# A change to a kernel

A Trainium2 kernel in raw Bass. Each change is traced through the code before it is run; then its result is given, and at the end why.

## The inputs

From the reference program:

~~~python
kernel_name = 'mk_decoder_preln_d1_seqx_r8_5bb291'
~~~

The reference program's inputs, by name, type and shape:

~~~text
x: float32 [8, 256, 128]
ctx_1024: float32 [8, 256, 128]
L0_attn_norm_w: float32 [128]
L0_attn_Wq: float32 [128, 1024]
L0_attn_Wkv: float32 [128, 2048]
L0_attn_Wout: float32 [1024, 128]
L0_attn_Wg: float32 [128, 16]
L0_ffn_Wg: float32 [128, 12]
L0_ffn_Wup: float32 [12, 128, 512]
L0_ffn_bup: float32 [12, 512]
L0_ffn_Wdown: float32 [12, 512, 128]
L0_ffn_bdown: float32 [12, 128]
~~~

## The kernel

This version passes the check below. Parts that the changes do not touch are left out, as marked.

~~~python
from contextlib import ExitStack
import numpy as np
import concourse.bass as bass
from concourse import mybir
F32 = mybir.dt.float32
F32R = mybir.dt.float32r
BF16 = mybir.dt.bfloat16
I32 = mybir.dt.int32
ALU = mybir.AluOpType
ACT = mybir.ActivationFunctionType
AX = mybir.AxisListType
P = 128
B, S, D = 8, 256, 128
T = S // P
NT = B * T
H, DH = 16, 64
PAIRS = H // 2
BLOCKS = 3
RH, RD = 16, 8
HALF = RH * RD * RD // 2
E, HID, TOPK = 12, 512, 3
HC = HID // P
N = B * S
SLOTS = 256
HALVES = SLOTS // P
TILES = (N * TOPK + E * (SLOTS - 1)) // SLOTS
EARLY = -(-((B - 2) * S * TOPK - E * (SLOTS - 1)) // SLOTS)
LATE = TILES - EARLY
DEPTH = 6
ROUNDS = -(-LATE // DEPTH)
CAP = N + SLOTS
PAD = S + SLOTS
ROWS = E * CAP + SLOTS
ROW = D + 2
SKIP = 1 << 20
FOUT = 4
SCALE = DH ** -0.5
NEG = -3.0e38
FOUND = 3.0e38
LN_EPS = 1e-5
RMS_EPS = float(np.finfo(np.float32).eps)
MAGIC = float(0x5F3759DF)
MAX8 = 8
LGW = E + MAX8
def retention_tables():
    half = RD // 2
    base = (np.arange(0, RD, 2, dtype=np.float32) + np.float32(0.4 * RD)) / np.float32(1.4 * RD)
    pos = np.arange(S, dtype=np.float32)
    scale = base[None, :] ** (pos / np.float32(512.0))[:, None]
    inv = np.float32(1.0) / np.float32(10000.0) ** (np.arange(half, dtype=np.float32) / np.float32(half))
    angle = pos[:, None] * inv[None, :]
    gamma = np.float32(1.0) - np.exp(np.linspace(np.log(1 / 32), np.log(1 / 512), RH)).astype(np.float32)
    decay = gamma.astype(np.float64)[None, :] ** np.arange(S)[:, None]
    sign = np.tile([-1.0, 1.0], half)
    out = []
    for s, g in ((scale, decay), (1.0 / scale, 1.0 / decay)):
        for f, w in ((np.cos(angle), np.ones(RD)), (np.sin(angle), sign)):
            t = np.repeat(f.astype(np.float64) * s, 2, axis=1) * w
            out.append((g[:, :, None] * t[:, None, :]).reshape(S, RH * RD))
    return np.stack(out).reshape(4, T, P, D).transpose(2, 0, 1, 3).astype(np.float32).copy()
def bc(ap, dim, n):
    shape = list(ap.shape)
    return ap.unsqueeze(dim).broadcast_to(shape[:dim] + [n] + shape[dim:])
def decoder(nc, x, ctx, norm_w, wq, wkv, wout, wg, f_wg, f_wup, f_bup, f_wdown, f_bdown, tables, out):
    with ExitStack() as stack:
        def sb(name, shape, dt=F32):
            return stack.enter_context(nc.sbuf_tensor(name, shape, dt))
        def bank(name):
            return stack.enter_context(nc.psum_tensor(name, [P, 512], F32))
        def sem(name):
            return stack.enter_context(nc.semaphore(name))
        x_all = sb("x_all", [P, NT, D])
        wq_sb = sb("wq_sb", [P, H * DH])
        wkv_sb = sb("wkv_sb", [P, 2 * H * DH])
        wout_sb = sb("wout_sb", [P, PAIRS, D])
        wg_sb = sb("wg_sb", [P, H])
        fwg_sb = sb("fwg_sb", [P, E])
        normw_sb = sb("normw_sb", [P, 1])
        tab = sb("tab", [P, 4, T, D])
        bup_sb = sb("bup_sb", [P, E, HC])
        bup_rows = sb("bup_rows", [E * HC, P])
        wqk_hi = sb("wqk_hi", [P, 2, H * DH], F32R)
        wqk_lo = sb("wqk_lo", [P, 2, H * DH], F32R)
        wv_hi = sb("wv_hi", [P, H * DH], F32R)
        wv_lo = sb("wv_lo", [P, H * DH], F32R)
        xT_hi = sb("xT_hi", [P, S], F32R)
        xT_lo = sb("xT_lo", [P, S], F32R)
        xN = sb("xN", [P, S])
        xN_hi = sb("xN_hi", [P, S], F32R)
        xN_lo = sb("xN_lo", [P, S], F32R)
        qk = sb("qk", [P, 2, S])
        ident = sb("ident", [P, P])
        ident16 = sb("ident16", [P, P], BF16)
        mask16 = sb("mask16", [P, 2, P], BF16)
        tri = sb("tri", [P, P])
        ones = sb("ones", [P, P])
        tri_r = sb("tri_r", [P, P], F32R)
        ones_r = sb("ones_r", [P, P], F32R)
        st6 = sb("st6", [P, NT, 6])
        mv = sb("mv", [P, NT, 2])
        rs1 = sb("rs1", [P, NT])
        ms = sb("ms", [P, NT])
        nwt = sb("nwt", [P, NT])
        nwa = sb("nwa", [P, NT])
        nwy = sb("nwy", [P, NT])
        xrn = sb("xrn", [P, T, D])
        gexp = sb("gexp", [P, T, H])
        gate1 = sb("gate1", [P, T, H])
        gate = sb("gate", [P, T, H])
        v_sb = sb("v_sb", [P, T, H, DH])
        nmx = sb("nmx", [P, 2, 2, 2])
        p_sb = sb("p_sb", [P, 2, 2, BLOCKS * P])
        pT = sb("pT", [P, 2, 2, (BLOCKS + 1) * P])
        total = sb("total", [P, 2, T, 2])
        rr = sb("rr", [P, T, 2])
        rg = sb("rg", [P, 2, T, P])
        oT = sb("oT", [P, PAIRS, T, P])
        x1b = sb("x1b", [P, T, D])
        x2b = sb("x2b", [P, T, D])
        bst = sb("bst", [P, T, 6])
        bmv = sb("bmv", [P, T, 2])
        brs = sb("brs", [P, T])
        brs3 = sb("brs3", [P, T])
        xn2 = sb("xn2", [P, T, D])
        xc3 = sb("xc3", [P, T, D])
        xn3 = sb("xn3", [P, T, D])
        xn3T = sb("xn3T", [P, S])
        ctx_b = sb("ctx_b", [P, T, D])
        kq1 = sb("kq1", [P, T, D])
        kq2 = sb("kq2", [P, T, D])
        kt = sb("kt", [P, T, D])
        qt = sb("qt", [P, T, D])
        kv = sb("kv", [P, T, 2, HALF])
        sum4 = sb("sum4", [P, HALF // RD, 4])
        sum2 = sb("sum2", [P, HALF // RD, 2])
        prod = sb("prod", [P, 2, HALF])
        ret = sb("ret", [P, T, D])
        lg = sb("lg", [P, T, LGW])
        top = sb("top", [P, T, MAX8])
        pick = sb("pick", [P, T, MAX8])
        rep = sb("rep", [P, T, LGW])
        hit = sb("hit", [P, T, E])
        dl = sb("dl", [P, T, E])
        el = sb("el", [P, T, E])
        es = sb("es", [P, T])
        er = sb("er", [P, T])
        hit16 = sb("hit16", [P, T, E], BF16)
        tri16 = sb("tri16", [P, P], BF16)
        ones16 = sb("ones16", [P, P], BF16)
        hw = sb("hw", [P, T, E])
        cwb = sb("cwb", [P, T, E])
        region = sb("region", [P, E])
        filled = sb("filled", [P, E])
        place = sb("place", [P, T, E])
        slot1 = sb("slot1", [P, T, E])
        last3 = sb("last3", [P, T, MAX8])
        same = sb("same", [P, T, TOPK, E])
        samew = sb("samew", [P, T, TOPK, E])
        slot_i = sb("slot_i", [P, T, TOPK], I32)
        result_row = sb("result_row", [P, T, TOPK], I32)
        packed = sb("packed", [P, T, TOPK, ROW])
        padding = sb("padding", [P, PAD // P, ROW])
        count = sb("count", [P, E])
        steps256 = sb("steps256", [P, N // SLOTS])
        more = sb("more", [P, E, N // SLOTS])
        tiles_of = sb("tiles_of", [P, E])
        upto = sb("upto", [P, E, E])
        uptot = sb("uptot", [P, E, E])
        ends = sb("ends", [P, E])
        tau = sb("tau", [P, ROUNDS * DEPTH])
        real = sb("real", [P, ROUNDS * DEPTH])
        held = sb("held", [P, DEPTH])
        landed = sb("landed", [P, DEPTH], I32)
        past = sb("past", [P, LATE, E])
        moved = sb("moved", [P, LATE, E])
        eid = sb("eid", [P, LATE])
        rows = sb("rows", [P, LATE])
        whole = sb("whole", [P, E])
        begun = sb("begun", [P, E])
        ahead = sb("ahead", [P, E])
        used = sb("used", [P, E])
        base = sb("base", [P, E + 1])
        jump = sb("jump", [P, E])
        tau256 = sb("tau256", [P, LATE])
        first_plan = sb("first_plan", [P, 2, EARLY], I32)
        plan = sb("plan", [P, 2, LATE], I32)
        pad_row = sb("pad_row", [P, E], I32)
        wup_sb = sb("wup_sb", [P, DEPTH, HID])
        wdn_sb = sb("wdn_sb", [P, DEPTH, HC, D])
        row_i = sb("row_i", [P, DEPTH, HALVES], I32)
        weight = sb("weight", [P, DEPTH, HALVES])
        bdn_sb = sb("bdn_sb", [P, E, D])
        xg = sb("xg", [P, DEPTH, HALVES, ROW])
        wup_hi = sb("wup_hi", [P, 2, HID], F32R)
        wup_lo = sb("wup_lo", [P, 2, HID], F32R)
        xgT_hi = sb("xgT_hi", [P, 2, SLOTS], F32R)
        xgT_lo = sb("xgT_lo", [P, 2, SLOTS], F32R)
        with nc.sbuf_tensor("kv_hi", [P, T, 2, HALF], F32R) as kv_hi, nc.sbuf_tensor("kv_lo", [P, T, 2, HALF], F32R) as kv_lo:
            pass
        hT = sb("hT", [P, 2, HC, SLOTS])
        y_in = sb("y_in", [P, TOPK * FOUT * D])
        y_sb = sb("y_sb", [P, DEPTH, HALVES, D])
        y3 = [a[:, 0:TOPK * FOUT * D].rearrange("p (k n d) -> p k n d", k=TOPK, n=FOUT) for a in (
            wkv_sb, y_in,
            p_sb[:, :, :, :].rearrange("p a h k -> p (a h k)"), pT[:, :, :, :].rearrange("p a h k -> p (a h k)"))]
        kv_last = wkv_sb[:, :].rearrange("p (t a n) -> p t a n", t=T, a=2)
        spare = sb("spare", [P, 1])
        spare_p = sb("spare_p", [P, 3 + T * TOPK])
        sc = stack.enter_context(nc.psum_tensor("sc", [P, 3, 512], F32))
        zb = bank("zb")
        tb = [bank("tb_a"), bank("tb_b")]
        ob = bank("ob")
        xb = bank("xb")
        ffn_up = [[sc[:, 0, :], sc[:, 2, :]], tb]
        ffn_T = sc[:, 1, :]
        def state_bank(b, half):
            return ob if b == B - 1 and half else xb
        def ffn_out(n):
            return ob if n > 1 and n % 2 == 0 else zb
        FIRST, OTHERS = slice(0, P), slice(P, H * DH)
        LAST_CHAIN = 3
        def score_bank(w, h):
            return 1 if h else 2 * w
        def score_place(w, h):
            return score_bank(w, h) - w
        ld_x, ld_xs, ld_wq, ld_wk, ld_wv, ld_wo, ld_n, ld_g, ld_tab, ld_bd, ld_ctx, stored = (
            sem(n) for n in ("ld_x", "ld_xs", "ld_wq", "ld_wk", "ld_wv", "ld_wo", "ld_n", "ld_g", "ld_tab", "ld_bd", "ld_ctx", "stored"))
        ld_e = [sem(f"ld_e{u}") for u in range(DEPTH)]
        ld_d = [sem(f"ld_d{u}") for u in range(DEPTH)]
        scattered = [sem(f"scattered{u}") for u in range(DEPTH)]
        dispatched, padded, ld_y = sem("dispatched"), sem("padded"), [sem(f"ld_y{c}") for c in range(NT // FOUT)]
        consts = sem("consts")
        consts_v = sem("consts_v")
        tables_ready = sem("tables_ready")
        pe_bup, a_bup, a_wqk = sem("pe_bup"), sem("a_bup"), sem("a_wqk")
        stat1 = sem("stat1")
        pe_S, pe_T, pe_PV, pe_Z, pe_XT, pe_G, pe_V, pe_OUT, pe_RET, pe_XN, pe_LG = (
            sem(n) for n in ("pe_S", "pe_T", "pe_PV", "pe_Z", "pe_XT", "pe_G", "pe_V", "pe_OUT",
                             "pe_RET", "pe_XN", "pe_LG"))
        v_nm, v_split, v_xlo, v_rg, v_norm, v_V, v_x1, v_x2, v_xn2, v_ret, v_xc3, v_xn3, v_lg, v_dl, v_xrn, v_chain = (
            sem(n) for n in ("v_nm", "v_split", "v_xlo", "v_rg", "v_norm", "v_V", "v_x1", "v_x2", "v_xn2", "v_ret", "v_xc3", "v_xn3",
                             "v_lg", "v_dl", "v_xrn", "v_chain"))
        a_P, a_PA, a_qk, a_hi_wv, a_PT, a_V, a_xT, a_xN, a_ge, a_xn3T, a_el = (
            sem(n) for n in ("a_P", "a_PA", "a_qk", "a_hi_wv", "a_PT", "a_V", "a_xT", "a_xN", "a_ge", "a_xn3T", "a_el"))
        a_kv, v_kv = sem("a_kv"), sem("v_kv")
        p_kv, p_q, p_sum, p_ret, p_pack, p_keep, p_cell, p_chain = (
            sem(n) for n in ("p_kv", "p_q", "p_sum", "p_ret", "p_pack", "p_keep", "p_cell", "p_chain"))
        pe_CNT, v_hit, v_filled, v_slot, v_pad, v_first, v_plan, v_fin = (sem(n) for n in ("pe_CNT", "v_hit", "v_filled", "v_slot", "v_pad", "v_first", "v_plan", "v_fin"))
        f_row = sem("f_row")
        f_T, f_hi, f_w, f_xg, f_up, f_gelu, f_dn, f_y, f_out = (
            sem(n) for n in ("f_T", "f_hi", "f_w", "f_xg", "f_up", "f_gelu", "f_dn", "f_y", "f_out"))
        xs = nc.dram_tensor("tokens_by_expert", (ROWS, ROW), F32, kind="Internal").ap()
        ys = nc.dram_tensor("results_by_token", (TOPK * N, D), F32, kind="Internal").ap()
        def at(b, per, k):
            if isinstance(b, tuple):
                return b[0] * per + (b[1] * per + k)
            return b * per + k
        def wait(eng, s, value):
            if not isinstance(value, int) or value > 0:
                eng.wait_ge(s, value)
        def back(b):
            return (b[0], b[1] - 1) if isinstance(b, tuple) else b - 1
        def after(b):
            return (b[0], b[1] + 1) if isinstance(b, tuple) else b + 1
        def tile_of(b, t):
            return (b[0] * T + (b[1] * T + t)) if isinstance(b, tuple) else b * T + t
        def lagged(cur, prev, s, lag):
            b = cur if s >= lag else prev
            if b is None:
                return None
            return b, (s - lag) % PAIRS
        block = stack.enter_context(nc.Block())
        @block.sync
        def _(sp):
            x_v = x.rearrange("b (t p) d -> p (b t) d", p=P)
            sp.dma_start(x_all[:, 0:T, :], x_v[:, 0:T, :]).then_inc(ld_x, 16)
            sp.dma_start(wkv_sb[:, 0:H * DH], wkv[:, 0:H * DH]).then_inc(ld_wk, 16)
            sp.dma_start(wkv_sb[:, H * DH:], wkv[:, H * DH:]).then_inc(ld_wv, 16)
            sp.dma_start(x_all[:, T:NT, :], x_v[:, T:NT, :]).then_inc(ld_xs, 16)
            sp.dma_start(tab[:, :, :, :], tables).then_inc(ld_tab, 16)
            sp.dma_start(ctx_b[:, :, :], ctx[0].rearrange("(t p) d -> p t d", p=P)).then_inc(ld_ctx, 16)
            sp.dma_start(wout_sb[:, :, :], wout.rearrange("(c p) d -> p c d", p=P)).then_inc(ld_wo, 16)
            sp.dma_start(fwg_sb[:, :], f_wg).then_inc(ld_wo, 16)
            sp.dma_start(bup_rows[:, :], f_bup.rearrange("e (c p) -> (e c) p", p=P)).then_inc(ld_wo, 16)
            sp.dma_start(bdn_sb[:, :, :], f_bdown.rearrange("(a e) d -> a e d", a=1).broadcast_to([P, E, D])).then_inc(ld_bd, 16)
            ctx_v = ctx.rearrange("b (t p) d -> b p t d", p=P)
            with sp.Fori(0, B - 1) as i:
                sp.wait_ge(p_kv, at((i, 1), T, 0))
                sp.dma_start(ctx_b[:, :, :], ctx_v[bass.ds(i + 1, 1)].rearrange("a p t d -> p (a t) d")).then_inc(ld_ctx, 16)
            dn_v = f_wdown.rearrange("e (c p) d -> e p c d", p=P)
            def load(n, table, k):
                u = n % DEPTH
                if n >= DEPTH:
                    sp.wait_ge(f_row, n - DEPTH + 1)
                r = sp.value_load(table[0:1, 0, k:k + 1], min_val=0, max_val=E * CAP)
                e = sp.value_load(table[0:1, 1, k:k + 1], min_val=0, max_val=E - 1)
                sp.dma_start(wup_sb[:, u, :], f_wup[bass.ds(e, 1)].rearrange("a p n -> p (a n)")).then_inc(ld_e[u], 16)
                if n == 0:
                    sp.wait_ge(dispatched, (1 + (B - 2) * T * TOPK) * 16)
                if n == EARLY:
                    sp.wait_ge(dispatched, (1 + B * T * TOPK) * 16)
                sp.dma_start(xg[:, u, :, :], xs[bass.ds(r, SLOTS), :].rearrange("(a p) w -> p a w", p=P)).then_inc(ld_e[u], 16)
                if n >= DEPTH:
                    sp.wait_ge(f_dn, n - DEPTH + 1)
                sp.dma_start(wdn_sb[:, u, :, :], dn_v[bass.ds(e, 1)].rearrange("a p c d -> p (a c) d")).then_inc(ld_d[u], 16)
            sp.wait_ge(v_first, 1)
            for n in range(DEPTH):
                load(n, first_plan, n)
            sp.wait_ge(v_pad, 1)
            with sp.Fori(0, E) as i:
                r = sp.value_load(pad_row[0:1, bass.ds(i, 1)], min_val=0, max_val=E * CAP - PAD)
                sp.dma_start(xs[bass.ds(r, PAD), :].rearrange("(a p) w -> p a w", p=P), padding[:, :, :]).then_inc(padded, 16)
            for n in range(DEPTH, EARLY):
                load(n, first_plan, n)
            sp.wait_ge(v_plan, 1)
            for n in range(EARLY, TILES):
                load(n, plan, n - EARLY)
            sp.wait_ge(v_plan, 2)
            reached = [sp.value_load(landed[0:1, j:j + 1], min_val=HALVES * 16,
                                     max_val=len(range((EARLY + j) % DEPTH, TILES, DEPTH)) * HALVES * 16) for j in range(DEPTH)]
            for j in range(DEPTH):
                sp.wait_ge(scattered[(EARLY + j) % DEPTH], reached[j])
            y_v = ys.rearrange("(k n p) d -> p k n d", k=TOPK, p=P)
            for c in range(NT // FOUT):
                for k in range(TOPK):
                    n = slice(c * FOUT, (c + 1) * FOUT)
                    sp.dma_start(y3[c][:, k, :, :], y_v[:, k, n, :]).then_inc(ld_y[c], 16)
            out_v = out.rearrange("b (t p) d -> p (b t) d", p=P)
            for c in range(NT // FOUT):
                n = slice(c * FOUT, (c + 1) * FOUT)
                sp.wait_ge(f_out, c + 1)
                sp.dma_start(out_v[:, n, :], x_all[:, n, :]).then_inc(stored, 16)
            sp.wait_ge(stored, 16 * (NT // FOUT))
            for u in range(DEPTH):
                sp.wait_ge(scattered[u], len(range(u, TILES, DEPTH)) * HALVES * 16)
        @block.gpsimd
        def _(pool):
            pool.memset(ident[:, :], 0.0).then_inc(p_chain, 1)
            pool.wait_ge(p_chain, 1)
            pool.affine_select(out=ident[:, :], in_=ident[:, :], compare_op=ALU.not_equal, fill=1.0, base=0,
                               pattern=[[-1, P]], channel_multiplier=1).then_inc(consts, 1)
            pool.memset(ident16[:, :], 0.0).then_inc(p_chain, 1)
            pool.memset(mask16[:, :, :], 0.0).then_inc(p_chain, 1)
            pool.memset(tri[:, :], 1.0).then_inc(p_chain, 1)
            pool.memset(tri16[:, :], 1.0).then_inc(p_chain, 1)
            pool.memset(upto[:, :, :], 1.0).then_inc(p_chain, 1)
            pool.wait_ge(p_chain, 6)
            pool.affine_select(out=ident16[:, :], in_=ident16[:, :], compare_op=ALU.not_equal, fill=1.0, base=0,
                               pattern=[[-1, P]], channel_multiplier=1).then_inc(consts, 1)
            pool.affine_select(out=mask16[:, :, :], in_=mask16[:, :, :], compare_op=ALU.is_ge, fill=NEG, base=0,
                               pattern=[[0, 2], [-1, P]], channel_multiplier=1).then_inc(consts, 1)
            for m in (tri, tri16):
                pool.affine_select(out=m[:, :], in_=m[:, :], compare_op=ALU.is_ge, fill=0.0, base=0,
                                   pattern=[[1, P]], channel_multiplier=-1).then_inc(consts, 1)
            exact = dict(allow_small_or_imprecise_dtypes=True)
            pool.iota(region[:, :], [[CAP, E]], base=0, channel_multiplier=0, **exact).then_inc(tables_ready, 1)
            pool.iota(steps256[:, :], [[SLOTS, N // SLOTS]], base=0, channel_multiplier=0, **exact).then_inc(tables_ready, 1)
            pool.iota(tau256[:, :], [[SLOTS, LATE]], base=0, channel_multiplier=0, **exact).then_inc(tables_ready, 1)
            pool.iota(tau[:, :], [[1, ROUNDS * DEPTH]], base=0, channel_multiplier=0, **exact).then_inc(tables_ready, 1)
            pool.iota(result_row[:, :, :], [[P, T], [N, TOPK]], base=0, channel_multiplier=1).then_inc(tables_ready, 1)
            pool.memset(padding[:, :, 0:D], 0.0)
            pool.memset(padding[:, :, D + 1:ROW], 0.0).then_inc(tables_ready, 1)
            pool.iota(padding[:, :, D:D + 1].bitcast(I32), [[0, PAD // P], [0, 1]], base=SKIP, channel_multiplier=0).then_inc(tables_ready, 1)
            pool.affine_select(out=upto[:, :, :], in_=upto[:, :, :], compare_op=ALU.is_ge, fill=0.0, base=0,
                               pattern=[[1, E], [-1, E]], channel_multiplier=0).then_inc(tables_ready, 1)
            pool.wait_ge(tables_ready, 7)
            pool.dma_start(xs[E * CAP:ROWS, :].rearrange("(a p) w -> p a w", p=P), padding[:, 0:SLOTS // P, :]).then_inc(dispatched, 16)
            pool.memset(spare_p[:, :], 0.0).then_inc(p_cell, 1)
            pool.wait_ge(ld_tab, 16)
            pool.wait_ge(v_split, 5)
            LINKS = 3 + 1 + 3
            BASE = 6
            def rotate(b, link0, src, dst, which):
                c, s = tab[:, 2 * which], tab[:, 2 * which + 1]
                def pairs(a):
                    return a.rearrange("p t (n two) -> p t n two", two=2)
                pool.tensor_tensor(kq1[:, :, :], src[:, :, :], c, ALU.mult).then_inc(p_chain, 1)
                for a, o in ((0, 1), (1, 0)):
                    pool.tensor_tensor(pairs(kq2[:, :, :])[:, :, :, a], pairs(src[:, :, :])[:, :, :, o],
                                       pairs(s)[:, :, :, a], ALU.mult).then_inc(p_chain, 1)
                pool.wait_ge(p_chain, at(b, LINKS, BASE + link0 + 3))
                return pool.tensor_tensor(dst[:, :, :], kq1[:, :, :], kq2[:, :, :], ALU.add)
            def keys(b, at_b, link0):
                pool.wait_ge(ld_ctx, at(b, 16, 16))
                rotate(at_b, link0, ctx_b, kt, 1).then_inc(p_chain, 1)
            def outer(b):
                wait(pool, pe_RET, at(b, 4, 0))
                keys(b, b, 0)
                pool.wait_ge(p_chain, at(b, LINKS, BASE + 4))
                for t in range(T):
                    products(t, kv).then_inc(p_kv, 1)
            def products(t, into):
                k = kt[:, t, :].rearrange("p (h d) -> p h d", h=RH)
                v = ctx_b[:, t, :].rearrange("p (h e) -> p h e", h=RH)
                o = into[:, t, :, :].rearrange("p a (h d e) -> p (a h) d e", d=RD, e=RD)
                return pool.tensor_tensor(o, bc(k, 3, RD), bc(v, 2, RD), ALU.mult)
            def retained(b, t):
                for half in range(2):
                    pool.wait_ge(v_ret, at(b, 4, 2 * t + half + 1))
                    n = 2 * (2 * t + half)
                    q4, q2 = sum4[:, :, :], sum2[:, :, :]
                    pr = prod[:, half, :].rearrange("p (n d) -> p n d", d=RD)
                    pool.tensor_tensor(q4, pr[:, :, 0:4], pr[:, :, 4:8], ALU.add).then_inc(p_sum, 1)
                    pool.wait_ge(p_sum, at(b, 8, n + 1))
                    pool.tensor_tensor(q2, q4[:, :, 0:2], q4[:, :, 2:4], ALU.add).then_inc(p_sum, 1)
                    pool.wait_ge(p_sum, at(b, 8, n + 2))
                    pool.tensor_tensor(ret[:, t, half * 64:(half + 1) * 64], q2[:, :, 0], q2[:, :, 1], ALU.add).then_inc(p_ret, 1)
            def queries(b, link0=4):
                if b == B - 2:
                    pool.wait_ge(p_chain, at(b, LINKS, BASE + link0))
                pool.wait_ge(v_xn2, at(b, 1, 1))
                rotate(b, link0, xn2, qt, 0).then_inc(p_q, 1)
            def carry(n):
                return pool.tensor_tensor(spare_p[:, n:n + 1], tri[:, 0:1], tri[:, 0:1], ALU.mult)
            def pack(b):
                pool.wait_ge(v_xn3, at(b, 1, 1))
                wait(pool, dispatched, at(b, 16 * T * TOPK, 16))
                carry(0)
                for t in range(T):
                    ins = pool.tensor_copy(packed[:, t, :, 0:D], bc(xn3[:, t, :], 1, TOPK))
                ins.then_inc(p_pack, 1)
            def send(b, n):
                t, k = divmod(n, TOPK)
                pool.indirect_dma_start(
                    out=xs, out_offset=bass.IndirectOffsetOnAxis(ap=slot_i[:, t, k:k + 1], axis=0),
                    in_=packed[:, t, k, :], in_offset=None).then_inc(dispatched, 16)
            def begin(b):
                if b == B - 1:
                    pool.wait_ge(padded, E * 16)
                pool.wait_ge(v_slot, at(b, 1, 1))
                pool.wait_ge(p_pack, at(b, 1, 1))
                carry(1)
            def dispatch(b, pace=None):
                begin(b)
                for n in range(T * TOPK):
                    if pace is not None and n:
                        pace(n)
                        carry(3 + n)
                    send(b, n)
            def keep(b):
                pool.wait_ge(v_x2, at(b, 1, 1))
                carry(2)
                pool.tensor_copy(x_all[:, bass.ds(tile_of(b, 0), T), :], x2b[:, :, :]).then_inc(p_keep, 1)
            outer(0)
            with pool.Fori(0, B - 2) as i:
                queries((i, 0))
                for t in range(T):
                    retained((i, 0), t)
                keep((i, 0))
                pack((i, 0))
                outer((i, 1))
                def pace(n):
                    cur = (i, 2)
                    if n in (1, 4):
                        pool.wait_ge(v_nm, at(cur, PAIRS, 3 + n // 4))
                    if n in (2, 5):
                        pool.wait_ge(a_P, at(cur, PAIRS, 3 + n // 4))
                    if n == 3:
                        pool.wait_ge(v_norm, at(cur, PAIRS, 1))
                dispatch((i, 0), pace)
            keys(B - 1, B - 2, 4)
            queries(B - 2, 8)
            retained(B - 2, 0)
            for t in range(T):
                products(t, kv_last).then_inc(p_kv, 1)
            retained(B - 2, 1)
            keep(B - 2)
            pack(B - 2)
            def scatter(n):
                u = n % DEPTH
                pool.wait_ge(p_cell, n + 1)
                pool.wait_ge(f_y, n + 1)
                carry(3).then_inc(p_cell, 1)
                for a in range(HALVES):
                    pool.indirect_dma_start(
                        out=ys, out_offset=bass.IndirectOffsetOnAxis(ap=row_i[:, u, a:a + 1], axis=0),
                        in_=y_sb[:, u, a, :], in_offset=None,
                        bounds_check=TOPK * N - 1, oob_is_err=False).then_inc(scattered[u], 16)
            begin(B - 2)
            for n in range(3):
                send(B - 2, n)
            queries(B - 1)
            send(B - 2, 3)
            retained(B - 1, 0)
            scatter(0)
            send(B - 2, 4)
            keep(B - 1)
            send(B - 2, 5)
            scatter(1)
            pack(B - 1)
            dispatch(B - 1)
            for n in range(2, TILES):
                scatter(n)
        @block.scalar
        def _(act):
            act.dma_start(wq_sb[:, :], wq).then_inc(ld_wq, 16)
            act.dma_start(normw_sb[:, :], norm_w.rearrange("(p a) -> p a", a=1)).then_inc(ld_n, 16)
            act.dma_start(wg_sb[:, :], wg).then_inc(ld_g, 16)
            def high_q(c):
                act.activation(wqk_hi[:, 0, c], wq_sb[:, c], ACT.Copy, scale=SCALE).then_inc(a_wqk, 1)
            def high_k(c):
                act.activation(wqk_hi[:, 1, c], wkv_sb[:, c], ACT.Copy).then_inc(a_wqk, 1)
            def xT_out(b):
                act.wait_ge(pe_XT, at(b, 1, 1))
                act.activation(xN[:, :], zb[:, S:2 * S], ACT.Copy, scale=normw_sb[:, 0:1])
                act.activation(xN_hi[:, :], zb[:, S:2 * S], ACT.Copy, scale=normw_sb[:, 0:1]).then_inc(a_xN, 1)
            def next_x(b):
                act.wait_ge(v_xlo, at(b, 1, 1))
                if b != 0:
                    act.wait_ge(pe_Z, at(back(b), PAIRS, PAIRS))
                act.activation(xT_hi[:, :], xN_hi[:, :], ACT.Copy)
                act.activation(xT_lo[:, :], xN_lo[:, :], ACT.Copy).then_inc(a_xT, 1)
            def qk_out(b, s):
                act.wait_ge(pe_Z, at(b, PAIRS, s + 1))
                act.activation(qk[:, :, :].rearrange("p h j -> p (h j)"), zb[:, :], ACT.Copy).then_inc(a_qk, 1)
            def probs(b, s):
                act.wait_ge(v_nm, at(b, PAIRS, s + 1))
                w = s % 2
                for h in (1, 0):
                    k, n = score_bank(w, h), score_place(w, h)
                    act.activation(p_sb[:, w, h, 0:P], sc[:, k, S:S + P], ACT.Exp, bias=nmx[:, w, 0, n:n + 1],
                                   accum_out=total[:, w, 0, h:h + 1])
                    act.activation(p_sb[:, w, h, P:3 * P], sc[:, k, 0:S], ACT.Exp, bias=nmx[:, w, 1, n:n + 1],
                                   accum_out=total[:, w, 1, h:h + 1]).then_inc(a_PA if h else a_P, 1)
            def pT_out(b, s):
                act.wait_ge(pe_T, at(b, PAIRS, s + 1))
                wait(act, v_norm, at(b, PAIRS, s - 1))
                for h in range(2):
                    ins = act.activation(pT[:, s % 2, h, :], tb[h][:, :], ACT.Copy)
                ins.then_inc(a_PT, 1)
            def v_out(b, n, src, t, half):
                act.wait_ge(pe_V, at(b, 4, n))
                act.activation(v_sb[:, t, half * 8:half * 8 + 8, 0:DH], src[:, :].rearrange("p (h d) -> p h d", h=8), ACT.Copy).then_inc(a_V, 1)
            def kv_high(b, t):
                act.wait_ge(p_kv, at(b, T, t + 1))
                act.activation(kv_hi[:, t, :, :], kv[:, t, :, :], ACT.Copy).then_inc(a_kv, 1)
            def step(cur, prev, nxt, s):
                split = cur is not None and prev is not None and s == 2
                if split:
                    kv_high(prev, 0)
                if cur is not None and s + 1 < PAIRS:
                    qk_out(cur, s + 1)
                    if split:
                        kv_high(prev, 1)
                elif cur is not None and nxt is not None:
                    qk_out(nxt, 0)
                if prev is not None and s == 7:
                    act.wait_ge(pe_XN, at(prev, 1, 1))
                    act.activation(xn3T[:, :], xb[:, 0:S], ACT.Copy).then_inc(a_xn3T, 1)
                if cur is not None:
                    if s == 7 and nxt is not None:
                        next_x(nxt)
                    if s == 0:
                        act.wait_ge(pe_G, at(cur, 1, 1))
                        act.activation(gexp[:, :, :].rearrange("p t h -> p (t h)"), xb[:, 32:32 + T * H], ACT.Exp, scale=-1.0).then_inc(a_ge, 1)
                    probs(cur, s)
                if (w := lagged(cur, prev, s, 1)) and (cur is not None or s < 1):
                    pT_out(*w)
                if s == 3 and nxt is not None:
                    xT_out(nxt)
                if cur is not None:
# ... lines 562 to 594 left out
            def gelu(n):
                if n == EARLY:
                    act.wait_ge(v_plan, 1)
                table, k = (first_plan, n) if n < EARLY else (plan, n - EARLY)
                x = act.value_load(table[0:1, 1, k:k + 1], min_val=0, max_val=E - 1)
                for j in range(2):
                    act.wait_ge(f_up, 2 * n + j + 1)
                    for m in range(2):
                        c = 2 * j + m
                        ins = act.activation(hT[:, n % 2, c, :], ffn_up[n % 2][j][:, m * SLOTS:(m + 1) * SLOTS],
                                             ACT.Gelu, bias=bup_sb[:, bass.ds(x, 1), c:c + 1].rearrange("p a c -> p (a c)"))
                    ins.then_inc(f_gelu, 1)
            def up_high(n):
                u = n % DEPTH
                act.wait_ge(ld_e[u], (n // DEPTH + 1) * 32)
                act.activation(wup_hi[:, n % 2, :], wup_sb[:, u, :], ACT.Copy).then_inc(f_w, 1)
            def tokens_high(n):
                act.wait_ge(f_T, n + 1)
                act.activation(xgT_hi[:, n % 2, :], ffn_T[:, 0:SLOTS], ACT.Copy).then_inc(f_hi, 1)
            def tile(n):
                if n + 1 < TILES:
                    up_high(n + 1)
                    tokens_high(n + 1)
                gelu(n)
# ... lines 619 to 633 left out
            def x_T(b):
                pe.wait_ge(v_xrn, at(b, 1, 1))
                for t in range(T):
                    ins = pe.transpose(zb[:, S + t * P:S + (t + 1) * P], xrn[:, t, :], ident[:, :])
                ins.then_inc(pe_XT, 1)
            def split_product(o, lhs, rhs, last):
                for n, (l, m) in enumerate(((0, 0), (0, 1), (1, 0))):
                    ins = pe.matmul(o, lhs[l], rhs[m], start=(n == 0), stop=(last and n == 2), skip_group_check=True)
                return ins
# ... lines 643 to 692 left out
            def weigh(b, s):
                pe.wait_ge(a_PT, at(b, PAIRS, s + 1))
                wait(pe, v_norm, at(b, PAIRS, s))
                if s == 0:
                    pe.wait_ge(v_V, at(b, 2, 2))
                    pe.wait_ge(a_V, at(b, 2, 2))
                for t in range(T):
                    for h in range(2):
                        ins = pe.matmul(ob[h * DH:(h + 1) * DH, t * P:S], v_sb[:, t, 2 * s + h, :],
                                        pT[:, s % 2, h, t * S:(2 + t) * P], start=(t == 0), stop=(t == 1), skip_group_check=True)
                ins.then_inc(pe_PV, 1)
            def expert_biases():
                pe.wait_ge(ld_wo, 48)
                pe.wait_ge(a_V, 1)
                pe.transpose(xb[:, 0:E * HC], bup_rows[:, :], ident[0:E * HC, 0:E * HC]).then_inc(pe_bup, 1)
            def gates(b, older):
                if older is not None:
                    pe.wait_ge(v_lg, at(older, 1, 1))
                else:
                    pe.wait_ge(ld_g, 16)
                for t in range(T):
                    ins = pe.matmul(xb[:, 32 + t * H:32 + (t + 1) * H], xN[:, t * P:(t + 1) * P], wg_sb[:, :], start=True, stop=True)
                ins.then_inc(pe_G, 1)
# ... lines 716 to 730 left out
            def project(cur, b, pairs):
                pe.wait_ge(a_bup, 1)
                if cur is not None:
                    pe.wait_ge(a_V, at(cur, 2, 1))
                else:
                    pe.wait_ge(v_filled, at(b, 1, 1))
                pe.wait_ge(v_norm, at(b, PAIRS, PAIRS))
                for s in pairs:
                    for t in range(T):
                        ins = pe.matmul(xb[:, t * P:(t + 1) * P], oT[:, s, t, :], wout_sb[:, s, :],
                                        start=(t == 0 and s == 0), stop=(s == PAIRS - 1), skip_group_check=True)
                return ins
# ... lines 743 to 764 left out
            def ffn_in(b):
                pe.wait_ge(v_xc3, at(b, 1, 1))
                pe.wait_ge(v_ret, at(b, 4, 4))
                for t in range(T):
                    ins = pe.transpose(xb[:, t * P:(t + 1) * P], xc3[:, t, :], ident[:, :])
                ins.then_inc(pe_XN, 1)
            def logits(b):
                pe.wait_ge(a_xn3T, at(b, 1, 1))
                for t in range(T):
                    ins = pe.matmul(xb[:, t * E:(t + 1) * E], xn3T[:, t * P:(t + 1) * P], fwg_sb[:, :], start=True, stop=True)
                ins.then_inc(pe_LG, 1)
            def counts(cur, b):
                pe.wait_ge(v_hit, at(b, 1, 1))
                if cur is not None:
                    pe.wait_ge(a_ge, at(cur, 1, 1))
                o = [xb[:, 64 + n * E:64 + (n + 1) * E] for n in range(3)]
                pe.matmul(o[0], tri16[:, :], hit16[:, 0, :], start=True, stop=True)
                pe.matmul(o[1], ones16[:, :], hit16[:, 0, :], start=True, stop=False)
                pe.matmul(o[1], tri16[:, :], hit16[:, 1, :], start=False, stop=True)
                pe.matmul(o[2], ones16[:, :], hit16[:, 0, :], start=True, stop=False)
                pe.matmul(o[2], ones16[:, :], hit16[:, 1, :], start=False, stop=True).then_inc(pe_CNT, 1)
# ... lines 786 to 820 left out
            def batch(cur, prev, nxt):
                for s in range(1, PAIRS):
                    step(cur, prev, nxt, None, s)
                step(nxt, cur, None, prev, 0)
# ... lines 825 to 832 left out
            def turn_tokens(n):
                u = n % DEPTH
                pe.wait_ge(ld_e[u], (n // DEPTH + 1) * 32)
                wait(pe, f_xg, n)
                for a in range(HALVES):
                    ins = pe.transpose(ffn_T[:, a * P:(a + 1) * P], xg[:, u, a, 0:D], ident[:, :])
                ins.then_inc(f_T, 1)
            def up(n):
                pe.wait_ge(f_xg, n + 1)
                wait(pe, f_gelu, 2 * (n - 1))
                for k in range(HC):
                    c = slice(k * P, (k + 1) * P)
                    ins = split_product(ffn_up[n % 2][k // 2][:, (k % 2) * SLOTS:(k % 2 + 1) * SLOTS],
                                        (wup_hi[:, n % 2, c], wup_lo[:, n % 2, c]),
                                        (xgT_hi[:, n % 2, :], xgT_lo[:, n % 2, :]), True)
                    if k % 2:
                        ins.then_inc(f_up, 1)
            def down(n):
                u = n % DEPTH
                pe.wait_ge(f_gelu, 2 * (n + 1))
                wait(pe, f_y, n if n == 1 else n - 1)
                if n == 2:
                    pe.wait_ge(v_ret, B * 4)
                pe.wait_ge(ld_d[u], (n // DEPTH + 1) * 16)
                for a in range(HALVES):
                    for k in range(HC):
                        ins = pe.matmul(ffn_out(n)[:, a * D:(a + 1) * D], hT[:, n % 2, k, a * P:(a + 1) * P],
                                        wdn_sb[:, u, k, :], start=(k == 0), stop=(k == HC - 1))
                ins.then_inc(f_dn, 1)
# ... lines 862 to 891 left out
        def _(dve):
# ... lines 893 to 899 left out
            def rsqrt(link, out_, val, n):
                y, a, t = nwy[:, 0:n], nwa[:, 0:n], nwt[:, 0:n]
                link(dve.tensor_single_scalar(t.bitcast(I32), val.bitcast(I32), 1, ALU.logical_shift_right))
                link(dve.tensor_scalar(y.bitcast(I32), t.bitcast(I32), -1.0, MAGIC, ALU.mult, ALU.add))
                for k in range(3):
                    link(dve.scalar_tensor_tensor(a, y, -0.5, y, ALU.mult, ALU.mult))
                    link(dve.scalar_tensor_tensor(t, a, 1.0, val, ALU.mult, ALU.mult))
                    link(dve.scalar_tensor_tensor(y if k < 2 else out_, t, 1.5, y, ALU.add, ALU.mult))
            n1 = [0]
            def link1(ins):
                n1[0] += 1
                ins.then_inc(stat1, 1)
                dve.wait_ge(stat1, n1[0])
            def first_stats(a, z):
                for n in range(a, z):
                    ins = dve.bn_stats(st6[:, n, :], x_all[:, n, :])
                return ins
            def first_moments(a, z):
                for n in range(a, z):
                    ins = dve.bn_aggr(mv[:, n, :], st6[:, n, :])
                return ins
            def first_scale(a, z):
                link1(dve.tensor_scalar(ms[:, a:z], mv[:, a:z, 1], 1.0 + RMS_EPS, LN_EPS * RMS_EPS, ALU.mult, ALU.add))
                rsqrt(link1, rs1[:, a:z], ms[:, a:z], z - a)
# ... lines 924 to 927 left out
            CHAIN = 50
            sent = [0]
            def chain(i=None):
                def link(ins, carry=False):
                    sent[0] += 1
                    ins.then_inc(v_chain, 1)
                    dve.wait_ge(v_chain, sent[0] if i is None else i * CHAIN + sent[0])
                    if carry:
                        dve.memset(spare[:, :], 0.0)
                return link
            def norm_in(b):
                wait(dve, pe_XT, at(b, 1, 0))
                for t in range(T):
                    n = tile_of(b, t)
                    ins = dve.tensor_scalar(xrn[:, t, :], x_all[:, bass.ds(n, 1), :].rearrange("p a d -> p (a d)"),
                                            mv[:, bass.ds(n, 1), 0], rs1[:, bass.ds(n, 1)], ALU.subtract, ALU.mult)
                ins.then_inc(v_xrn, 1)
            def maxima(b, s):
                dve.wait_ge(pe_S, at(b, PAIRS, s + 1))
                w = s % 2
                dve.tensor_reduce(nmx[:, w, 0, :], sc[:, w:w + 2, S:S + P], AX.X, ALU.max, negate=True)
                dve.tensor_reduce(nmx[:, w, 1, :], sc[:, w:w + 2, 0:S], AX.X, ALU.max, negate=True).then_inc(v_nm, 1)
            def x_low(b):
                dve.wait_ge(a_xN, at(b, 1, 1))
                dve.tensor_tensor(xN_lo[:, :], xN[:, :], xN_hi[:, :], ALU.subtract).then_inc(v_xlo, 1)
            def ratio(b, s, link):
                if s == 0:
                    dve.wait_ge(a_ge, at(b, 1, 1))
                    link(dve.tensor_scalar(gate1[:, :, :], gexp[:, :, :], 1.0, None, ALU.add))
                    link(dve.reciprocal(gate[:, :, :], gate1[:, :, :]))
                dve.wait_ge(a_P, at(b, PAIRS, s + 1))
                link(dve.reciprocal(rr[:, :, :], total[:, s % 2, :, :]))
                dve.tensor_tensor(rg[:, s % 2, :, :].rearrange("p t (h d) -> p t h d", h=2), bc(rr[:, :, :], 3, DH),
                                  bc(gate[:, :, 2 * s:2 * s + 2], 3, DH), ALU.mult).then_inc(v_rg, 1)
            def scale_out(b, s):
                dve.wait_ge(pe_PV, at(b, PAIRS, s + 1))
                dve.tensor_tensor(oT[:, s, :, :], ob[:, 0:S].rearrange("p (t i) -> p t i", t=T),
                                  pT[:, s % 2, :, BLOCKS * P:], ALU.mult).then_inc(v_norm, 1)
            def v_out(b, n, src, t, half):
                dve.wait_ge(pe_V, at(b, 4, n))
                dve.tensor_copy(v_sb[:, t, half * 8:half * 8 + 8, 0:DH], src[:, :].rearrange("p (h d) -> p h d", h=8)).then_inc(v_V, 1)
            def centre(link, src, dst):
                for t in range(T):
                    ins = dve.bn_stats(bst[:, t, :], src[:, t, :])
                link(ins, carry=True)
                for t in range(T):
                    ins = dve.bn_aggr(bmv[:, t, :], bst[:, t, :])
                link(ins)
                for t in range(T):
                    ins = dve.tensor_scalar(dst[:, t, :], src[:, t, :], bmv[:, t, 0:1], None, ALU.subtract)
                return ins
            def deviation(link, dst):
                link(dve.tensor_scalar(dst[:, :], bmv[:, :, 1], LN_EPS, None, ALU.add))
                rsqrt(link, dst[:, :], dst[:, :], T)
            def first_residual(b, link):
                dve.wait_ge(pe_OUT, at(b, 1, 1))
                ins = dve.tensor_tensor(x1b[:, :, :], x_all[:, bass.ds(tile_of(b, 0), T), :],
                                        xb[:, 0:S].rearrange("p (t d) -> p t d", t=T), ALU.add)
                ins.then_inc(v_x1, 1)
                dve.wait_ge(v_x1, at(b, 1, 1))
                centre(link, x1b, xn2).then_inc(v_xn2, 1)
            def kv_low(b, t):
                dve.wait_ge(a_kv, at(b, T, t + 1))
                dve.tensor_tensor(kv_lo[:, t, :, :], kv[:, t, :, :], kv_hi[:, t, :, :], ALU.subtract).then_inc(v_kv, 1)
            def read_state(b, t, half):
                n = 2 * t + half
                dve.wait_ge(pe_RET, at(b, 4, n + 1))
                if n == 0:
                    dve.wait_ge(p_q, at(b, 1, 1))
                if n >= 2:
                    dve.wait_ge(p_ret, at(b, 4, n - 1))
                q = qt[:, t, half * 64:(half + 1) * 64].rearrange("p (h d) -> p h d", h=8)
                dve.tensor_tensor(prod[:, half, :].rearrange("p (h e d) -> p h e d", h=8, e=RD),
                                  state_bank(b, half)[:, :].rearrange("p (h d e) -> p h e d", h=8, d=RD),
                                  bc(q, 2, RD), ALU.mult).then_inc(v_ret, 1)
            def add_state(t, half, link):
                link(dve.tensor_reduce(ret[:, t, half * 64:(half + 1) * 64], prod[:, half, :].rearrange("p (n d) -> p n d", d=RD), AX.X, ALU.add))
            def second_residual(b, link):
                dve.wait_ge(p_ret, at(b, 4, 4 if b != B - 1 else 2))
                for t in range(T):
                    ins = dve.scalar_tensor_tensor(x2b[:, t, :], ret[:, t, :], brs[:, t:t + 1], x1b[:, t, :], ALU.mult, ALU.add)
                ins.then_inc(v_x2, 1)
                dve.wait_ge(v_x2, at(b, 1, 1))
                centre(link, x2b, xc3).then_inc(v_xc3, 1)
            def scale_third():
                for t in range(T):
                    ins = dve.tensor_scalar(xn3[:, t, :], xc3[:, t, :], brs3[:, t:t + 1], None, ALU.mult)
                ins.then_inc(v_xn3, 1)
            def route_a(b, link):
                dve.wait_ge(pe_LG, at(b, 1, 1))
                dve.tensor_tensor(lg[:, :, 0:E], xb[:, 0:T * E].rearrange("p (t e) -> p t e", t=T),
                                  bc(brs3[:, :], 2, E), ALU.mult).then_inc(v_lg, 1)
                dve.wait_ge(consts_v, 3)
                dve.wait_ge(v_lg, at(b, 1, 1))
                for t in range(T):
                    ins = dve.max(top[:, t, :], lg[:, t, :])
                link(ins)
                dve.tensor_tensor(dl[:, :, :], lg[:, :, 0:E], bc(top[:, :, 0], 2, E), ALU.subtract).then_inc(v_dl, 1)
            def choose(link):
                link(dve.tensor_copy(pick[:, :, 0:TOPK], top[:, :, 0:TOPK]), carry=True)
                for t in range(T):
                    ins = dve.match_replace(rep[:, t, :], pick[:, t, :], lg[:, t, :], FOUND)
                link(ins)
                dve.tensor_single_scalar(hit16[:, :, :], rep[:, :, 0:E], FOUND, ALU.is_equal).then_inc(v_hit, 1)
                link(dve.tensor_single_scalar(hit[:, :, :], rep[:, :, 0:E], FOUND, ALU.is_equal))
            def route_b(b, link):
                dve.wait_ge(pe_CNT, at(b, 1, 1))
                link(dve.tensor_tensor(place[:, :, :], xb[:, 64:64 + T * E].rearrange("p (t e) -> p t e", t=T),
                                       bc(filled[:, :], 1, T), ALU.add))
                dve.tensor_tensor(slot1[:, :, :], place[:, :, :], hit[:, :, :], ALU.mult)
                dve.tensor_tensor(filled[:, :], filled[:, :], xb[:, 64 + T * E:64 + 3 * E], ALU.add).then_inc(v_filled, 1)
                dve.wait_ge(a_el, at(b, 1, 1))
                link(dve.tensor_tensor(hw[:, :, :], hit[:, :, :], el[:, :, :], ALU.mult))
                link(dve.tensor_reduce(es[:, :], hw[:, :, :], AX.X, ALU.add))
                link(dve.reciprocal(er[:, :], es[:, :]))
                dve.tensor_tensor(cwb[:, :, :], hw[:, :, :], bc(er[:, :], 2, E), ALU.mult)
            def route_c(b, link):
# ... lines 1045 to 1051 left out
                link(dve.tensor_tensor(same[:, :, :, :], bc(slot1[:, :, :], 2, TOPK), bc(last3[:, :, 0:TOPK], 3, E), ALU.is_equal))
                dve.tensor_copy(packed[:, :, :, D].bitcast(I32), result_row[:, :, :])
                link(dve.tensor_tensor(samew[:, :, :, :], same[:, :, :, :], bc(cwb[:, :, :], 2, TOPK), ALU.mult))
                dve.tensor_reduce(packed[:, :, :, D + 1], samew[:, :, :, :], AX.X, ALU.add).then_inc(v_slot, 1)
                link(dve.tensor_scalar(result_row[:, :, :], result_row[:, :, :], float(S), None, ALU.add))
            def step(cur, prev, nxt, older, s, link):
# ... lines 1058 to 1103 left out
            def batch(cur, prev, nxt, link):
                for s in range(2, PAIRS):
                    step(cur, prev, nxt, None, s, link)
                    if s == 2 and nxt is not None:
                        norm_in(nxt)
                for s in range(2):
                    step(nxt, cur, None, prev, s, link)
            def low_q(c):
                dve.scalar_tensor_tensor(wqk_lo[:, 0, c], wq_sb[:, c], SCALE, wqk_hi[:, 0, c], ALU.mult, ALU.subtract).then_inc(v_split, 1)
            def low_k(c):
                dve.tensor_tensor(wqk_lo[:, 1, c], wkv_sb[:, c], wqk_hi[:, 1, c], ALU.subtract).then_inc(v_split, 1)
# ... lines 1115 to 1140 left out
            M = N // SLOTS
            def tile_ends(link, todo):
                link(dve.tensor_tensor(uptot[:, :, :], upto[:, :, :], bc(todo, 1, E), ALU.mult))
                link(dve.tensor_reduce(ends[:, :], uptot[:, :, :], AX.X, ALU.add))
            def tile_rows(link, total, n, table):
                link(dve.tensor_tensor(begun[:, :], total, ends[:, :], ALU.subtract))
                link(dve.scalar_tensor_tensor(base[:, 0:E], begun[:, :], float(SLOTS), region[:, :], ALU.mult, ALU.add))
                link(dve.tensor_tensor(jump[:, :], base[:, 1:E + 1], base[:, 0:E], ALU.subtract))
                link(dve.tensor_tensor(past[:, 0:n, :], bc(ends[:, :], 1, n), bc(tau[:, 0:n], 2, E), ALU.is_le))
                link(dve.tensor_tensor(moved[:, 0:n, :], past[:, 0:n, :], bc(jump[:, :], 1, n), ALU.mult))
                dve.tensor_reduce(eid[:, 0:n], past[:, 0:n, :], AX.X, ALU.add)
                link(dve.tensor_reduce(rows[:, 0:n], moved[:, 0:n, :], AX.X, ALU.add))
                dve.tensor_scalar(table[:, 1, :], eid[:, 0:n], float(E - 1), None, ALU.min)
                link(dve.tensor_tensor(rows[:, 0:n], rows[:, 0:n], tau256[:, 0:n], ALU.add))
                return dve.tensor_scalar(table[:, 0, :], rows[:, 0:n], base[:, 0:1], float(E * CAP), ALU.add, ALU.min)
# ... lines 1156 to 1167 left out
            def late_plan(link):
                link(dve.tensor_tensor(count[:, :], filled[:, :], region[:, :], ALU.subtract))
                link(dve.tensor_tensor(more[:, :, :], bc(count[:, :], 2, M), bc(steps256[:, :], 1, E), ALU.is_gt))
                link(dve.tensor_reduce(whole[:, :], more[:, :, :], AX.X, ALU.add))
                link(dve.tensor_tensor(tiles_of[:, :], whole[:, :], used[:, :], ALU.subtract))
                tile_ends(link, tiles_of[:, :])
                tile_rows(link, whole[:, :], LATE, plan).then_inc(v_plan, 1)
            def tiles_held(link):
                link(dve.tensor_scalar(real[:, :], tau[:, :], ends[:, E - 1:E], None, ALU.is_lt))
                link(dve.tensor_reduce(held[:, :], real[:, :].rearrange("p (g u) -> p u g", u=DEPTH), AX.X, ALU.add))
                done = [len(range((EARLY + j) % DEPTH, EARLY, DEPTH)) for j in range(DEPTH)]
                for j, n in enumerate(done):
                    ins = dve.tensor_scalar(landed[:, j:j + 1], held[:, j:j + 1], float(n), float(HALVES * 16), ALU.add, ALU.mult)
                ins.then_inc(v_plan, 1)
            def tokens(n):
                u = n % DEPTH
                dve.wait_ge(f_hi, n + 1)
                dve.tensor_tensor(xgT_lo[:, n % 2, :], ffn_T[:, 0:SLOTS], xgT_hi[:, n % 2, :], ALU.subtract)
                dve.wait_ge(f_w, n + 1)
                dve.tensor_tensor(wup_lo[:, n % 2, :], wup_sb[:, u, :], wup_hi[:, n % 2, :], ALU.subtract).then_inc(f_xg, 1)
                if n >= DEPTH:
                    dve.wait_ge(scattered[u], n // DEPTH * 16 * HALVES)
                dve.tensor_copy(row_i[:, u, :], xg[:, u, :, D].bitcast(I32))
                dve.tensor_copy(weight[:, u, :], xg[:, u, :, D + 1]).then_inc(f_row, 1)
            def results(n):
                u = n % DEPTH
                table, k = (first_plan, n) if n < EARLY else (plan, n - EARLY)
                if n == 0:
                    dve.wait_ge(ld_bd, 16)
                x = dve.value_load(table[0:1, 1, k:k + 1], min_val=0, max_val=E - 1)
                dve.wait_ge(f_dn, n + 1)
                link(dve.tensor_tensor(y_sb[:, u, :, :], ffn_out(n)[:, 0:HALVES * D].rearrange("p (a d) -> p a d", a=HALVES),
                                  bdn_sb[:, bass.ds(x, 1), :].broadcast_to([P, HALVES, D]), ALU.add))
                for a in range(HALVES):
                    ins = dve.tensor_scalar(y_sb[:, u, a, :], y_sb[:, u, a, :], weight[:, u, a:a + 1], None, ALU.mult)
                ins.then_inc(f_y, 1)
# ... lines 1204 to 1245 left out
            def linkp(ins):
                fin[0] += 1
                ins.then_inc(v_fin, 1)
                dve.wait_ge(v_fin, fin[0])
# ... lines 1250 to 1258 left out
_INS = ['x', 'ctx_1024', 'L0_attn_norm_w', 'L0_attn_Wq', 'L0_attn_Wkv', 'L0_attn_Wout', 'L0_attn_Wg', 'L0_ffn_Wg',
        'L0_ffn_Wup', 'L0_ffn_bup', 'L0_ffn_Wdown', 'L0_ffn_bdown']
def kernel(**inputs):
# ... lines 1262 to 1268 left out
    for name, a in arrays.items():
        args.append(nc.dram_tensor(name, a.shape, mybir.dt.from_np(a.dtype), kind="ExternalInput").ap())
    args.append(nc.dram_tensor("out_0", (B, S, D), F32, kind="ExternalOutput").ap())
# ... lines 1272 to 1275 left out
~~~

## The check

Each version is built for the chip and then run in the instruction-level simulator with its race detector on. The run must end, and the outputs must be finite and agree with the reference within bounds. A version can fail by a data race, a semaphore race, a deadlock, NaN or inf, wrong values, a read of memory that it has not written, or a refusal by the build. The simulator fills memory that was never written with NaN and refuses most reads of bytes that still belong to an earlier tile.

## Change 1, to the kernel above

~~~diff
--- before.py
+++ after.py
@@ -31,7 +31,7 @@
 CAP = N + SLOTS
 PAD = S + SLOTS
 ROWS = E * CAP + SLOTS
-ROW = D + 2
+ROW = D + 16
 SKIP = 1 << 20
 FOUT = 4
 SCALE = DH ** -0.5
@@ -358,6 +358,7 @@
             pool.iota(tau256[:, :], [[SLOTS, LATE]], base=0, channel_multiplier=0, **exact).then_inc(tables_ready, 1)
             pool.iota(tau[:, :], [[1, ROUNDS * DEPTH]], base=0, channel_multiplier=0, **exact).then_inc(tables_ready, 1)
             pool.iota(result_row[:, :, :], [[P, T], [N, TOPK]], base=0, channel_multiplier=1).then_inc(tables_ready, 1)
+            pool.memset(packed[:, :, :, D + 2:ROW], 0.0)
             pool.memset(padding[:, :, 0:D], 0.0)
             pool.memset(padding[:, :, D + 1:ROW], 0.0).then_inc(tables_ready, 1)
             pool.iota(padding[:, :, D:D + 1].bitcast(I32), [[0, PAD // P], [0, 1]], base=SKIP, channel_multiplier=0).then_inc(tables_ready, 1)
~~~

### Trace

1. The hunks, in order.
   - `ROW = D + 2` becomes `D + 16`, so 130 becomes 144. This touches `packed` [P, 2, 3, ROW], `padding` [P, 4, ROW], `xg` [P, 6, 2, ROW] and the DRAM tensor `xs` (ROWS, ROW).
   - A Pool memset of `packed[:, :, :, D + 2:ROW]`, that is columns 130 to 143, is added before the two `padding` memsets. It has no increment. No PSUM bank or semaphore is added.

2. Space. Growth per partition is 6·56 = 336 for `packed`, 4·56 = 224 for `padding` and 12·56 = 672 for `xg`: 1232 bytes. The constants are TILES = 9204 // 256 = 35, EARLY = ceil(1548/256) = 7, LATE = 28 and ROUNDS = 5. Old running sums:
   - `x_all` through `wv_lo`: 54068.
   - `xT_hi` through `v_sb`: 74996.
   - through `oT`: 99652; through `kv`: 119188; through `ret`: 125844.
   - through `result_row`: 128324; `packed` 3120 and `padding` 2080 give 133524.
   - planning tables through `pad_row`: 139168.
   - `wup_sb`, `wdn_sb`, `row_i`, `weight`, `bdn_sb`: 169984; `xg` 6240: 176224.
   - `wup_hi/lo`, `xgT_hi/lo`: 188512.
   - `hT` 8192, `y_in` 6144, `y_sb` 6144: 208992; the spares: 209032.

   The new sum is 210264. The Trainium skill's page on SBUF gives 224 − 16, or about 208 KiB, as usable. That leaves about 2,550 bytes. If small tensors round to 32 bytes, roughly 650 more bytes go, which still fits.

3. Does the growth shift the overlay of `kv_hi` and `kv_lo` on later tensors? They occupy the 16384 bytes after `xgT_lo`; `hT`, `y_in` and the first 2048 bytes of `y_sb` follow at the same relative places. `xg` lies before them and moves both by an equal amount, so the overlap is identical. The views in `y3` and `kv_last` use no ROW.

4. Who writes each of the 144 columns of `packed` before a send? `pack` writes 0:128 by `packed[:, t, :, 0:D]`. `route_c` writes column 128 through `packed[:, :, :, D].bitcast(I32)` and column 129 through the reduce into `D + 1`. The new memset writes 130:144 for both t and all three k. Nothing printed writes those later, so batches 0 through 7 all send zeros there. No NaN gap remains.

5. Is the memset finished before `send` reads it by DMA, given no increment of its own? The next memset of `padding[:, :, 0:D]` also has none, and the following one increments `tables_ready`. The count is five iotas = 5, memset = 6, padding iota = 7, `upto` select = 8; `pool.wait_ge(tables_ready, 7)` therefore reaches the padding iota. An instruction completes when all eight cores are done, and each core takes its shares in order, as the Trainium skill's GPSIMD page describes. The seventh increment thus comes after the packed memset. The first `send` is later still, behind `v_slot` and `p_pack`.

6. Could the memset collide with a write of other columns? `pack` is on Pool and touches 0:128. The DVE writes are columns 128 and 129, after routing of batch 0, whose chain passes through Pool's `p_q` and `p_ret`, both after the wait of 7. Bytes are disjoint as well.

7. `padding`: `0:D`, `D + 1:ROW` and the iota at D cover 0:128, 129:144 and 128. The second memset widens with ROW, so no column is unwritten. The initial DMA of `padding[:, 0:2, :]` fills `xs` rows 27648 to 27903; the later Fori writes 512 rows from each `pad_row`.

8. The scatter and load. `out=xs` takes its row length from `xs`, and `packed[:, t, k, :]` supplies 144 elements, so slot i lands at i·576 bytes. The load `xs[bass.ds(r, SLOTS), :]` and `xg[:, u, :, :]` both use 144 columns. With r ≤ 27648, r + 256 ≤ 27904 = ROWS. Each run is 576 contiguous bytes, two per partition, far from 65,535 descriptors.

9. Consumers of `xg`: `turn_tokens` reads `0:D`; `tokens` reads D and D + 1. These column positions are unchanged, and byte offset 512 is 4-byte aligned. Columns 130 and up are carried but never used in arithmetic.

10. Semaphores: DMA increments stay 16 per transfer, so `dispatched`, `padded`, `ld_e` and `scattered` thresholds hold. The hidden part of `route_c` is left out; its printed stores do not depend on ROW.

11. The memset operand is a Pool write of fp32 SBUF, 14 contiguous elements stepped by 144 over six groups, starting at partition 0, which is legal.

12. Forecast: the riskiest new access is the DMA read of columns 130:144, closed by the memset and `pool.wait_ge(tables_ready, 7)`. Space fits with about 2 KiB left. The version should pass with the same values.

Verdict before the run: it passes the check (chance of passing: 95 in 100).

### Result

The version passed the check. It also gave the right result on a Trainium2 chip.

## Why change 1 passed

A near version read memory that it had not written, or went out of bounds:

~~~text
RuntimeError: Attempt to read data for sbuf tensor packed (id: 95) accessed memory that's partially uninitialized
~~~

From that version to this one:

~~~diff
--- before.py
+++ after.py
@@ -359,4 +359,5 @@
             pool.iota(tau[:, :], [[1, ROUNDS * DEPTH]], base=0, channel_multiplier=0, **exact).then_inc(tables_ready, 1)
             pool.iota(result_row[:, :, :], [[P, T], [N, TOPK]], base=0, channel_multiplier=1).then_inc(tables_ready, 1)
+            pool.memset(packed[:, :, :, D + 2:ROW], 0.0)
             pool.memset(padding[:, :, 0:D], 0.0)
             pool.memset(padding[:, :, D + 1:ROW], 0.0).then_inc(tables_ready, 1)
~~~

The likeliest break was uninitialized bytes in the widened rows. With `ROW = D + 16`, `send` reads 144 columns of `packed[:, t, k, :]`. `pack` writes 0 to 127, and `route_c` writes column D and column D + 1. Columns 130 to 143 have no other printed writer. The line `pool.memset(packed[:, :, :, D + 2:ROW], 0.0)` fills all six rows per partition once, and no later printed line overwrites them.

The near version differs only by lacking that line. Its message names `packed` as "partially uninitialized". The reading instruction is not named, so it is likely the first `send`, whose source is the whole row.

The memset has no increment, but Pool issues it before the `padding` iota, whose increment is the seventh of `tables_ready`. `pool.wait_ge(tables_ready, 7)` then stands ahead of every send. The Trainium skill's GPSIMD page has each core start the next instruction after its own share, and completion needs all eight cores.

The rule, taken from the message, is that every byte a DMA reads must have been written. Printed consumers of `xg` use only columns 0 to 129, so on a chip the missing memset would likely move unused bytes. That version is not run there.

The trace in hindsight. Step 4 decided it: it assigned columns 0:128, 128, 129 and 130:144 to their writers, and step 5 ordered the new writer before the sends. The recount agrees: growth 336 + 224 + 672 = 1232 bytes, new sum 210264, about 2,550 bytes below the usable total of about 212,800, and a seventh `tables_ready` increment at the padding iota. The pass settles the doubt on space in step 2, where the padding of small tensors was an estimate of "roughly 650" bytes. Steps 4 and 10 touch `route_c`, partly left out; its printed stores carried the argument.

To carry over. When a row is widened and a DMA sends the whole row, list the writer of every column of the source tile, including columns nobody consumes, and check that an unsignalled fill is ordered before the first send.
